# A change to a kernel

A Trainium2 kernel in raw Bass for eight cores. Each change is traced through the code before it is run; then its result is given, and at the end why.

## The inputs

From the reference program:

~~~python
kernel_name = 'mk_sandwich_d1_jaxref_1024_bd904d'
def setup_inputs(seed: int = 0):
    np.random.seed(seed)
    _w = jnp.asarray
    def _L0_attn_setup():
        import jax, jax.numpy as jnp
        import numpy as np
        B, N, E = (2, 2048, 1024)
        H, D = (16, 64)
        BASE = 10000.0
        EPS = 1e-05
        def _lrpe(x, offset=0):
            x = jax.nn.silu(x)
            b, n, h, d = x.shape
            inv_freq = BASE ** (-(jnp.arange(d // 2, dtype=jnp.float32) * 2.0) / d)
            pos = jnp.arange(n, dtype=jnp.float32) + offset
            ang = pos[:, None] * inv_freq[None, :]
            cos = jnp.cos(ang)[None, :, None, :].astype(x.dtype)
            sin = jnp.sin(ang)[None, :, None, :].astype(x.dtype)
            x1, x2 = (x[..., :d // 2], x[..., d // 2:])
            return jnp.concatenate([x1 * cos - x2 * sin, x1 * sin + x2 * cos], axis=-1)
        key = jax.random.key(seed)
        ks = jax.random.split(key, 8)
        std = 0.02
        return {'x': jax.random.normal(ks[0], (B, N, E), dtype=jnp.float32), 'Wq': jax.random.normal(ks[1], (E, E), dtype=jnp.float32) * std, 'Wk': jax.random.normal(ks[2], (E, E), dtype=jnp.float32) * std, 'Wv': jax.random.normal(ks[3], (E, E), dtype=jnp.float32) * std, 'Wo': jax.random.normal(ks[4], (E, E), dtype=jnp.float32) * std, 'Wg1': jax.random.normal(ks[5], (E, D), dtype=jnp.float32) * std, 'Wg2': jax.random.normal(ks[6], (D, E), dtype=jnp.float32) * std, 'gamma': jnp.ones((E,), dtype=jnp.float32), 'beta': jnp.zeros((E,), dtype=jnp.float32)}
    _L0_attn_in = _L0_attn_setup()
    def _L0_ffn_setup():
        import jax, jax.numpy as jnp
        import numpy as np
        B, F, D, H, E, K = (4, 2048, 1024, 2048, 8, 2)
        key = jax.random.key(seed)
        ks = jax.random.split(key, 9)
        sc = lambda k, shape, fan_in: jax.random.normal(k, shape, jnp.float32) * fan_in ** (-0.5)
        return {'x': jax.random.normal(ks[0], (B, F, D), jnp.float32), 'rw1': sc(ks[1], (D, D), D), 'rb1': jnp.zeros((D,), jnp.float32), 'rw2': sc(ks[2], (D, E), D), 'rb2': jnp.zeros((E,), jnp.float32), 'ew1': sc(ks[3], (E, D, H), D), 'eb1': jnp.zeros((E, H), jnp.float32), 'ew2': sc(ks[4], (E, H, D), H), 'eb2': jnp.zeros((E, D), jnp.float32)}
    _L0_ffn_in = _L0_ffn_setup()
    _d = {
        "L0_attn_x": _L0_attn_in["x"],
        "L0_attn_Wq": _L0_attn_in["Wq"],
        "L0_attn_Wk": _L0_attn_in["Wk"],
        "L0_attn_Wv": _L0_attn_in["Wv"],
        "L0_attn_Wo": _L0_attn_in["Wo"],
        "L0_attn_Wg1": _L0_attn_in["Wg1"],
        "L0_attn_Wg2": _L0_attn_in["Wg2"],
        "L0_attn_gamma": _L0_attn_in["gamma"],
        "L0_attn_beta": _L0_attn_in["beta"],
        "L0_ffn_rw1": _L0_ffn_in["rw1"],
        "L0_ffn_rb1": _L0_ffn_in["rb1"],
        "L0_ffn_rw2": _L0_ffn_in["rw2"],
        "L0_ffn_rb2": _L0_ffn_in["rb2"],
        "L0_ffn_ew1": _L0_ffn_in["ew1"],
        "L0_ffn_eb1": _L0_ffn_in["eb1"],
        "L0_ffn_ew2": _L0_ffn_in["ew2"],
        "L0_ffn_eb2": _L0_ffn_in["eb2"],
    }
    _x0 = _d["L0_attn_x"]
    _d["L0_attn_x"] = jax.random.normal(jax.random.fold_in(jax.random.key(seed), 1), (8, 4096, 1024), dtype=_x0.dtype)
    del _x0
    return _d
~~~

## The kernel

This version passes the check below. Parts that the changes do not touch are left out, as marked.

~~~python
import numpy as np
import ml_dtypes
from contextlib import ExitStack
import concourse.bass as bass
import concourse.mybir as mybir
from concourse.bass_utils import run_bass_kernel_spmd
F32 = mybir.dt.float32
BF16 = mybir.dt.bfloat16
U32 = mybir.dt.uint32
AF = mybir.ActivationFunctionType
ALU = mybir.AluOpType
AX = mybir.AxisListType
NB, NTOK, E = 8, 4096, 1024
H, D = 16, 64
C = 128
NCH = NTOK // C
KT = E // 128
NEXP, DH = 8, 2048
KT2 = DH // 128
EPS = 1e-5
RBASE = 10000.0
UNIT = 128
TB = 2 * UNIT
NPAIR, NSINGLE = 32, 7
NBLK = NPAIR + NSINGLE
FIRST1 = 24
NCOL = NBLK + 1
NCAST = 7
NF32 = 12
PIECE = 16
NLATE = 2 * (NEXP - NCAST) * 128 // PIECE
NPAD = TB
NROW = NEXP * NTOK + NBLK * TB
NIT = NCH + 3
GROUPS = [(4 * g, 4) for g in range(7)] + [(28, 3), (31, 1)]
NG = len(GROUPS)
NX = 7
NT = 3
NL = 8
NS = 4
NY = 12
SKIP = 4096
# ... lines 43 to 56 left out
    def __init__(self, eng, sem):
        self.eng, self.sem, self.n = eng, sem, 0
    def done(self, inst):
        inst.then_inc(self.sem, 1)
        self.n += 1
    def wait(self):
        self.eng.wait_ge(self.sem, self.n)
def transpose_order():
    uses = [("ln", 0)]
    for i in range(NIT):
        for kind, c in (("t", i - 3), ("o", i - 2), ("ln", i + 1), ("q", i), ("k", i)):
            if 0 <= c < NCH and (kind, c) != ("ln", 0):
                uses.append((kind, c))
    return {use: n + 1 for n, use in enumerate(uses)}
def group_of(c):
    return next(g for g, (first, n) in enumerate(GROUPS) if first <= c < first + n)
def r1_tiles(i):
    if i < 6:
        return None, ()
    if i >= NCH:
        return 6 + i - NCH, range(4 if i == NCH else 0, KT)
    m = (i - 6) % 4 * 2
    return (i - 6) // 4, (m, m + 1)
def logits_group(i):
    if i > NCH:
        return 6 + i - NCH - 1
    return (i - 10) // 4 if i >= 10 and (i - 10) % 4 == 0 else None
def ranks_group(i):
    return (i - 11) // 4 if i >= 11 and (i - 11) % 4 == 0 and i < NCH else None
def ranks_late(i):
    return 6 + i - NCH - 1 if i > NCH else None
def count(n, buffers):
    return len(range(n, NCH, buffers))
def halves(b):
    return (1,) if FIRST1 <= b < NBLK - 1 and b % 2 == 0 else (0, 1)
def weights_of(b):
    return 1 if b == NBLK - 1 else b % 2
def upto(b):
    return sum(len(halves(n)) for n in range(b))
def nth(b, j):
    return upto(b) + halves(b).index(j) + 1
def pairs_upto(b):
    return sum(len(halves(n)) == 2 for n in range(b))
def user_of(b, j):
    return b - 1 if j in halves(b - 1) else b - 2
def half_no(b, j):
    return nth(b, j) - 1
def sums_before(b, n):
    return len(range(n, upto(b), NS))
def fetches(b):
    return sum(3 if n < NF32 else 1 for n in range(b + 1) if weights_of(n) == weights_of(b))
def same_parity(b):
    return sum(len(halves(n)) for n in range(b % 2, b + 1, 2))
TR = transpose_order()
def build():
    nc = bass.Bass("TRN2", target_bir_lowering=False)
    dt = nc.dram_tensor
    x = dt("x", [NTOK, E], F32, kind="ExternalInput")
    Wq = dt("Wq", [E, E], F32, kind="ExternalInput")
    Wk = dt("Wk", [E, E], F32, kind="ExternalInput")
# ... lines 117 to 121 left out
    beta_fm = dt("beta_fm", [128, KT], F32, kind="ExternalInput")
    rw1 = dt("rw1", [E, E], F32, kind="ExternalInput")
    rb1_fm = dt("rb1_fm", [128, KT], F32, kind="ExternalInput")
    rw2 = dt("rw2", [E, NEXP], F32, kind="ExternalInput")
    rb2_b = dt("rb2_b", [128, NEXP], F32, kind="ExternalInput")
    ew1 = dt("ew1", [NEXP * 128 * 2, KT * DH // 2], F32, kind="ExternalInput")
    eb1_rows = dt("eb1_rows", [NEXP * 128, KT2], F32, kind="ExternalInput")
    ew2 = dt("ew2", [NEXP * 128 * 2, KT2 * E // 2], F32, kind="ExternalInput")
    eb2 = dt("eb2", [NEXP, E], F32, kind="ExternalInput")
    cosr = dt("cosr", [C, NCH * 32], F32, kind="ExternalInput")
    sinr = dt("sinr", [C, NCH * 32], F32, kind="ExternalInput")
    triu_in = dt("triu", [C, C], F32, kind="ExternalInput")
    ltri_in = dt("ltri", [C, C], F32, kind="ExternalInput")
    ident_in = dt("ident", [C, C], F32, kind="ExternalInput")
    out = dt("out", [NTOK, E], F32, kind="ExternalOutput")
    x1s = dt("x1s", [NTOK, E], F32, kind="Internal")
    ts_ = dt("ts", [NTOK + NPAD, E], BF16, kind="Internal")
    ys = dt("ys", [NTOK + NPAD, E], F32, kind="Internal")
    slots = dt("slots", [NROW, 3], F32, kind="Internal")
    w1s = dt("w1s", [NEXP * 128, KT * DH], BF16, kind="Internal")
    w2s = dt("w2s", [NEXP * 128, KT2 * E], BF16, kind="Internal")
    with ExitStack() as ctx:
        def sb(name, shape, d):
            return ctx.enter_context(nc.sbuf_tensor(name, shape, d))
        def ps(name, shape, d):
            return ctx.enter_context(nc.psum_tensor(name, shape, d))
        def sem(name):
            return ctx.enter_context(nc.semaphore(name))
        half = KT * DH
        wA = sb("wA", [128, 2 * half], BF16)
        wB = sb("wB", [128, 2 * half], BF16)
        w1b = [wA[:, 0:half], wB[:, 0:half]]
        w2b = [wA[:, half:2 * half], wB[:, half:2 * half]]
        def square(w, n):
            return w[:, n * KT * E:(n + 1) * KT * E].rearrange("p (k n) -> p k n", k=KT)
        Wq_bf, Wk_bf, Wv_bf, Wo_bf = [square(wA, n) for n in range(4)]
        rw1_bf = square(wB, 0)
        tTb = wB[:, KT * E:KT * E + 2 * KT * 512].rearrange("p (a k t) -> p a k t", a=2, k=KT)
        r1b = wB[:, half:half + KT * 512].rearrange("p (k t) -> p k t", k=KT)
        x6 = wB[:, half + KT * 512:2 * half].bitcast(F32).rearrange("p (a n) -> p a n", a=6)
        x1h = [w.bitcast(F32).rearrange("p (a n) -> p a n", a=8)
               for w in (w1b[0], w2b[0], w1b[1])]
        scr = sb("scr", [128, 34 * 1024], BF16)
        def carver():
            taken = [0]
            def take(n, d=BF16):
                o, m = taken[0], n * (2 if d == F32 else 1)
                taken[0] = o + m
                v = scr[:, o:o + m]
                return v.bitcast(F32) if d == F32 else v
            return take
        take = carver()
        lnb = take(E)
        ln1T = take(KT * C).rearrange("p (k t) -> p k t", k=KT)
        qs, ks, rt = take(E, F32), take(E, F32), take(E, F32)
        qro = take(E)
        kro = [take(E), take(E)]
# ... lines 179 to 188 left out
        cosb, sinb = [angles[:, n * NCH * 32:(n + 1) * NCH * 32].rearrange(
            "p (c d) -> p c d", c=NCH) for n in range(2)]
        xb = [x6[:, n, :] for n in range(6)] + [take(E, F32)]
        Wg1_bf = take(KT * D).rearrange("p (k n) -> p k n", k=KT)
        rtk = take(E, F32)
        room = angles
        used = [0]
        def temp(n, d=F32):
            o = used[0]
            m = n if d == F32 else n // 2
            used[0] = o + m
            return room[:, o:o + m] if d == F32 else room[:, o:o + m].bitcast(d)
        cmp = temp(NEXP * 32, BF16).rearrange("p (x i) -> p x i", x=NEXP)
        nn = temp(2 * NEXP).rearrange("p (a x) -> p a x", a=2)
        Sn = temp(NEXP)
        cum = temp(2 * NEXP).rearrange("p (a x) -> p a x", a=2)
        wgt = temp(2 * NEXP).rearrange("p (a x) -> p a x", a=2)
        m1, qq = temp(1), temp(1)
        G = temp(2 * NCOL * 8, BF16).rearrange("p (a c x) -> p a c x", a=2, x=8)
        Gn = temp(2 * NCOL * 8, BF16).rearrange("p (a c x) -> p a c x", a=2, x=8)
        es = temp(2 * NCOL).rearrange("p (a c) -> p a c", a=2)
        ss = temp(2 * NCOL).rearrange("p (a c) -> p a c", a=2)
        isS, bey, ee, vv, tt, same, wf, raw, skip, wk = [temp(NCOL) for _ in range(10)]
        fS = temp(8)
        take = carver()
        xg = [take(2 * E).rearrange("p (a n) -> p a n", a=2) for _ in range(2)]
        xT = [take(KT * TB).rearrange("p (k t) -> p k t", k=KT) for _ in range(2)]
        hT = take(KT2 * TB).rearrange("p (k t) -> p k t", k=KT2)
        yo = [take(E, F32) for _ in range(2)]
        eb2b = [take(E, F32) for _ in range(2)]
        x1x = take(5 * E, F32).rearrange("p (a n) -> p a n", a=5)
        yo += [take(E, F32) for _ in range(2)]
        take = carver()
        yt = ([take(E, F32) for _ in range(4)] +
              [w2b[1].bitcast(F32)[:, n * E:(n + 1) * E] for n in range(8)])
        x1l = take(3 * E, F32).rearrange("p (a n) -> p a n", a=3)
        def x1_of(c):
            if c < 24:
                return x1h[c // 8][:, c % 8, :], c // 8
            return (x1x[:, c - 24, :], 3) if c < 29 else (x1l[:, c - 29, :], 4)
        def y_of(c):
            return yt[c] if c < NY else x1_of(c - NY)[0]
        Wg2_bf = sb("Wg2_bf", [D, E], BF16)
        g1b = sb("g1b", [D, C], BF16)
        identbf = sb("identbf", [C, C], BF16)
        ltri = sb("ltri_sb", [C, C], BF16)
        ones128 = sb("ones128", [128, 128], BF16)
        trium = sb("trium", [C, C], F32)
        gamma_sb = sb("gamma_sb", [128, KT], F32)
        beta_sb = sb("beta_sb", [128, KT], F32)
        mhalf = sb("mhalf", [128, 1], F32)
        st = sb("st", [128, 4, 2, 6], F32)
        mv = sb("mv", [128, 4, 2], F32)
        ve = sb("ve", [128, 4, 2], F32)
        rs = sb("rs", [128, 4, 2], F32)
        nm3 = sb("nm3", [128, NCH], F32)
        X, O, A, X1 = range(4)
# ... lines 246 to 249 left out
        mx = sb("mx", [128, 4, 8], F32)
        ix = sb("ix", [128, 4, 8], U32)
        ixf = sb("ixf", [128, 4, 2], F32)
        oh = sb("oh", [128, 2, 4, NEXP], F32)
# ... lines 254 to 258 left out
        rf = sb("rf", [128, 4, 2], F32)
        ridx = sb("ridx", [128, NCH, 2], U32)
        dd = sb("dd", [128, 4], F32)
        dth = sb("dth", [128, 4], F32)
        pay = sb("pay", [128, NCH, 2, 3], F32)
        io8 = sb("io8", [128, 4, NEXP], F32)
        base8 = sb("base8", [128, 4, NEXP], F32)
# ... lines 266 to 297 left out
        x1_out = [sem(f"x1_out{n}") for n in range(NX)]
# ... lines 299 to 323 left out
        dd_done, dth_done, pay_done = sem("dd_done"), sem("dth_done"), sem("pay_done")
        m_done, rank_mm, rank_ev = sem("m_done"), sem("rank_mm"), sem("rank_ev")
        ridx_done = sem("ridx_done")
        n_mm, lists_done, table_done = sem("n_mm"), sem("lists_done"), sem("table_done")
        lst_in = [sem(f"lst_in{i}") for i in range(NL)]
        eb1_in = [sem(f"eb1_in{i}") for i in range(4)]
        eb2_in = [sem("eb2_in0"), sem("eb2_in1")]
        xg_in = [sem("xg_in0"), sem("xg_in1")]
        w1_in = [sem("w1_in0"), sem("w1_in1")]
        w2_in = [sem("w2_in0"), sem("w2_in1")]
        w1_pre, w2_pre = sem("w1_pre"), sem("w2_pre")
        xt_mm, xt_ev = sem("xt_mm"), sem("xt_ev")
        h_mm, h_ev = sem("h_mm"), sem("h_ev")
        o_mm, o_ev, base_done = sem("o_mm"), sem("o_ev"), sem("base_done")
        y_add = [sem(f"y_add{n}") for n in range(NS)]
        x1_in = [sem(f"x1_in{n}") for n in range(5)]
        y_in = [sem(f"y_in{n}") for n in range(NY)]
        fmv_done, frs_done = sem("fmv_done"), sem("frs_done")
        yn_done, ob_done = sem("yn_done"), sem("ob_done")
        o_out = [sem(f"o_out{n}") for n in range(NY)]
        def zero_y(e, q):
            rows = NTOK // 16
            e.dma_start(ys[q * rows:(q + 1) * rows, :].rearrange(
                "(p c) (a n) -> p (c a) n", c=2, a=2),
                zero[:, :].unsqueeze(1).to_broadcast([128, 4, E // 2])).then_inc(y_zero, 16)
        def prog_sync(e):
            for c in range(2):
                e.dma_start(xb[c], x[c * C:(c + 1) * C, :]).then_inc(x_in[c], 16)
            e.dma_start(cosb, cosr[:, :].rearrange("p (c d) -> p c d", c=NCH)).then_inc(tab_in, 16)
            e.dma_start(sinb, sinr[:, :].rearrange("p (c d) -> p c d", c=NCH)).then_inc(tab_in, 16)
            e.dma_start(trium[:, :], triu_in[:, :]).then_inc(misc_in, 16)
            e.dma_start(gamma_sb[:, :], gamma_fm[:, :]).then_inc(misc_in, 16)
            e.dma_start(beta_sb[:, :], beta_fm[:, :]).then_inc(misc_in, 16)
            e.dma_start(rb1_sb[:, :], rb1_fm[:, :]).then_inc(misc_in, 16)
            e.dma_start(rb2_sb[:, :], rb2_b[:, :]).then_inc(misc_in, 16)
            e.wait_ge(wv_in, 16)
            for c in range(2, NX):
                e.dma_start(xb[c], x[c * C:(c + 1) * C, :]).then_inc(x_in[c], 16)
            e.wait_ge(g_init, 2)
            sl = slots[:, :].rearrange("(p i) c -> p (i c)", i=256)
# ... lines 364 to 366 left out
            e.wait_ge(v_init, 1)
            for a in range(2):
                e.dma_start(ts_[NTOK + a * 128:NTOK + (a + 1) * 128, :], zero[:, :].bitcast(BF16)
                            ).then_inc(pad_out, 16)
                e.dma_start(ys[NTOK + a * 128:NTOK + (a + 1) * 128, :].rearrange(
                    "p (a n) -> p a n", a=2),
                    zero[:, :].unsqueeze(1).to_broadcast([128, 2, E // 2])).then_inc(pad_out, 16)
            for i in range(NIT):
                c = i - 3
                if c >= 0:
                    e.wait_ge(t_done, c + 1)
                    e.dma_start(ts_[c * C:(c + 1) * C, :], tb[c % NT]).then_inc(t_out[c % NT], 16)
                c = i - 2
                if 0 <= c < NCH:
                    e.wait_ge(x1_done, c + 1)
                    e.dma_start(x1s[c * C:(c + 1) * C, :], xb[c % NX]).then_inc(x1_out[c % NX], 16)
                c = i - 4
                n = c + NX
                if c >= 0 and n < NCH:
                    e.wait_ge(x1_out[c % NX], 16 * (c // NX + 1))
                    e.dma_start(xb[n % NX], x[n * C:(n + 1) * C, :]).then_inc(x_in[n % NX], 16)
                if i >= NIT - 5:
                    for q in range((i - NIT + 5) * 16 // 5, (i - NIT + 6) * 16 // 5):
                        zero_y(e, q)
                if i == NCH:
                    e.wait_ge(cast0_out[0], 16)
                    e.wait_ge(k_mm, NCH)
                    e.dma_start(w1b[0], w1s[0:128, :]).then_inc(w1_pre, 16)
                if i == NIT - 1:
                    e.wait_ge(cast0_out[1], 16)
                    e.wait_ge(v_mm, NCH)
                    e.wait_ge(ao_mm, NCH)
                    e.dma_start(w2b[0], w2s[0:128, :]).then_inc(w2_pre, 16)
            for n in range(NX):
                e.wait_ge(x1_out[n], 16 * count(n, NX))
            x1v = x1s[:, :].rearrange("(c p) n -> p c n", p=C)
            e.wait_ge(h_mm, KT2)
            e.dma_start(x1x, x1v[:, 24:29, :]).then_inc(x1_in[3], 16)
            e.wait_ge(h_mm, KT2 * (NBLK - 2))
            e.dma_start(x1h[0], x1v[:, 0:8, :]).then_inc(x1_in[0], 16)
            e.wait_ge(o_mm, upto(NBLK - 2))
            e.dma_start(x1h[1], x1v[:, 8:16, :]).then_inc(x1_in[1], 16)
            e.wait_ge(h_mm, KT2 * NBLK)
            e.dma_start(x1h[2], x1v[:, 16:24, :]).then_inc(x1_in[2], 16)
            for n in range(NS):
                e.wait_ge(y_add[n], 16 * sums_before(NBLK, n))
            e.wait_ge(o_mm, upto(NBLK))
            for c in range(NY):
                e.dma_start(yt[c], ys[c * C:(c + 1) * C, :]).then_inc(y_in[c], 16)
            e.dma_start(x1l, x1v[:, 29:32, :]).then_inc(x1_in[4], 16)
            for c in range(NY, NCH):
                e.wait_ge(ob_done, c - NY + 1)
                e.dma_start(y_of(c), ys[c * C:(c + 1) * C, :]).then_inc(y_in[c % NY], 16)
        def prog_gpsimd(e):
            def load(dst, src, signal):
                e.dma_start(dst, src[:, :].rearrange("(k p) n -> p k n", p=128)
                            ).then_inc(signal, 16)
            e.dma_start(identbf[:, :], ident_in[:, :]).then_inc(id_in, 16)
            load(Wq_bf, Wq, wq_in)
            load(Wk_bf, Wk, wk_in)
            load(Wv_bf, Wv, wv_in)
            load(Wg1_bf, Wg1, wg_in)
            e.dma_start(Wg2_bf[:, :], Wg2[:, :]).then_inc(wg_in, 16)
            load(Wo_bf, Wo, wo_in)
            load(rw1_bf, rw1, rw_in)
            load(rw2_bf[:, :, :], rw2, rw_in)
            e.dma_start(ltri[:, :], ltri_in[:, :]).then_inc(rw_in, 16)
            step = Steps(e, g_step)
            def rstd(kind, n, eps, nmr):
                e.wait_ge(mv_done[kind], n)
                step.done(e.tensor_scalar(ve[:, kind, 1:2], mv[:, kind, 1:2], eps, None, ALU.add))
                step.done(e.tensor_scalar(ve[:, kind, 0:1], mv[:, kind, 0:1], -1.0, None, ALU.mult))
                step.wait()
                step.done(e.tensor_tensor(rs[:, kind, 0:1], ve[:, kind, 1:2], mhalf[:, :], ALU.pow))
                step.wait()
                e.tensor_tensor(nmr, ve[:, kind, 0:1], rs[:, kind, 0:1], ALU.mult
                                ).then_inc(rs_done[kind], 1)
            step.done(e.memset(mhalf[:, :], -0.5))
            step.wait()
            rstd(X, 1, EPS, rs[:, X, 1:2])
            iu = init.bitcast(U32)
            e.iota(iu[:, :, 0], pattern=[[1, 256]], base=NTOK, channel_multiplier=0
                   ).then_inc(g_init, 1)
            e.memset(init[:, :, 1:3], 0.0).then_inc(g_init, 1)
            pu = pay[:, :, :, :].bitcast(U32)
            for k in range(2):
                e.iota(pu[:, :, k, 0], pattern=[[C, NCH]], base=0, channel_multiplier=1
# ... lines 454 to 457 left out
            for t, pattern, base, mult in (
# ... lines 459 to 473 left out
                e.iota(t, pattern=pattern, base=base, channel_multiplier=mult,
                       allow_small_or_imprecise_dtypes=True).then_inc(g_init, 1)
            e.memset(pay[:, :, 0, 2], 1.0).then_inc(g_init, 1)
            e.memset(pay[:, :, 1, 2], 0.0).then_inc(g_init, 1)
            e.memset(ones128[:, :], 1.0).then_inc(g_init, 1)
            def scatter(c):
                g = group_of(c)
                if c == 0:
                    e.wait_ge(list_out, 32)
                    e.wait_ge(g_init, 21)
                if c == GROUPS[g][0]:
                    e.wait_ge(ridx_done, g + 1)
                    e.wait_ge(pay_done, g + 1)
                for k in range(2):
                    e.indirect_dma_start(
                        slots[:, :], bass.IndirectOffsetOnAxis(ridx[:, c, k:k + 1], 0),
                        pay[:, c, k, :], None).then_inc(slot_out, 16)
            def cast(second, first, last, signal):
                dst, src = ((w1s, ew1), (w2s, ew2))[second]
                e.dma_start(dst[first:last, :],
                            src[:, :].rearrange("(r q) n -> r (q n)", q=2)[first:last, :],
                            max_dma_last_dim=8192).then_inc(signal, 16)
            for i in range(NIT):
# ... lines 497 to 499 left out
                for n in range(2 * NCAST):
                    if n * NCH // (2 * NCAST) == i:
                        m = n // 2 * 128
                        cast(n % 2, m, m + 128, cast_out if n >= 2 else cast0_out[n])
                if 12 <= i < NCH:
                    scatter(i - 12)
# ... lines 506 to 524 left out
                        e.wait_ge(x1_done, c)
                    rstd(A, c + 1, EPS, nm3[:, c:c + 1])
                c = i - 1
                if 0 <= c < NCH:
                    if c > 0:
                        e.wait_ge(oln_done, c)
                    rstd(O, c + 1, 4.0 * EPS, rs[:, O, 1:2])
                c = i - 2
                if 0 <= c < NCH:
                    if c > 0:
                        e.wait_ge(t_done, c)
                    rstd(X1, c + 1, EPS, rs[:, X1, 1:2])
            for c in range(28, NCH):
                scatter(c)
            blocks_gpsimd(e, cast)
            for q in range(NCH // 2):
                e.wait_ge(fmv_done, 2 * (q + 1))
                if q >= 2:
                    e.wait_ge(yn_done, 2 * (q - 1))
                k = slice(q % 2 * 2, q % 2 * 2 + 2)
                step.done(e.tensor_scalar(ve[:, k, 1], mv[:, k, 1], EPS, None, ALU.add))
                step.done(e.tensor_scalar(ve[:, k, 0], mv[:, k, 0], -1.0, None, ALU.mult))
                step.wait()
                step.done(e.tensor_tensor(rs[:, k, 0], ve[:, k, 1],
                                          mhalf[:, :].to_broadcast([128, 2]), ALU.pow))
                step.wait()
                step.done(e.tensor_tensor(ve[:, k, 0], ve[:, k, 0], rs[:, k, 0], ALU.mult))
                step.wait()
                e.tensor_tensor(rs[:, k, 1], ve[:, k, 0], nm3[:, 2 * q:2 * q + 2], ALU.add
                                ).then_inc(frs_done, 1)
        def blocks_gpsimd(e, cast):
            last_row, last_token = e.to_reg(NEXP * 128 - 1), e.to_reg(NTOK + NPAD - 1)
            last_expert = e.to_reg(NEXP - 1)
            def list_in(b):
                if len(halves(b)) == 2:
                    e.indirect_dma_start(
                        lst[b % NL][:, :, :].rearrange("p a c -> p (a c)"), None,
                        slots[:, :].rearrange("(r a) c -> r (a c)", a=2),
                        bass.IndirectOffsetOnAxis(lidx[:, b:b + 1], 0)).then_inc(lst_in[b % NL], 16)
                else:
                    n = (b - FIRST1) // 2
                    e.indirect_dma_start(
                        lst[b % NL][:, 1, :], None, slots[:, :],
                        bass.IndirectOffsetOnAxis(lidx1[:, n:n + 1], 0)).then_inc(lst_in[b % NL], 16)
            def tokens_in(b):
                e.wait_ge(lst_in[b % NL], 16 * (b // NL + 1))
                ids = lst[b % NL][:, :, :].bitcast(U32)
                for j in halves(b):
                    e.indirect_dma_start(
                        xg[b % 2][:, j, :], None, ts_[:, :],
                        bass.IndirectOffsetOnAxis(ids[:, j, 0:1], 0)).then_inc(xg_in[b % 2], 16)
            def bias1_in(b):
                e.indirect_dma_start(
                    eb1b[b % 4][:, :], None, eb1_rows[:, :],
                    bass.IndirectOffsetOnAxis(eidx[:, b:b + 1], 0)).then_inc(eb1_in[b % 4], 16)
            def bias2_in(b):
                e.indirect_dma_start(
                    eb2b[b % 2], None, eb2[:, :],
                    bass.IndirectOffsetOnAxis(bidx[:, b:b + 1], 0),
                    bounds_check=last_expert, oob_is_err=False).then_inc(eb2_in[b % 2], 16)
            last_half, last_cast = e.to_reg(NEXP * 128 * 2 - 1), e.to_reg(NCAST * 128 - 1)
            def weights_in(b, dst, table, signal):
                e.indirect_dma_start(
                    dst[weights_of(b)], None, table[0:NCAST * 128, :] if b < NF32 else table[:, :],
                    bass.IndirectOffsetOnAxis(widx[:, b:b + 1], 0),
                    bounds_check=last_cast if b < NF32 else last_row,
                    oob_is_err=False).then_inc(signal[weights_of(b)], 16)
            def other_in(b, dst, source, signal):
                if b >= NF32:
                    return
                e.wait_ge(signal[weights_of(b)], 16 * (fetches(b) - 2))
                for q in range(2):
                    e.indirect_dma_start(
                        dst[weights_of(b)][:, q * half // 2:(q + 1) * half // 2], None, source[:, :],
                        bass.IndirectOffsetOnAxis(widx32[:, q, b:b + 1], 0),
                        bounds_check=last_half, oob_is_err=False).then_inc(signal[weights_of(b)], 16)
            e.wait_ge(lists_done, 1)
            e.wait_ge(slot_out, 16 * 2 * NCH)
            for b in range(2):
                list_in(b)
            for n in range(NT):
                e.wait_ge(t_out[n], 16 * count(n, NT))
            e.wait_ge(pad_out, 64)
            tokens_in(0)
# ... lines 609 to 624 left out
            for n in range(NX):
                e.wait_ge(x1_out[n], 16 * count(n, NX))
            e.wait_ge(l_mm, NG)
            weights_in(1, w2b, w2s, w2_in)
            bias2_in(1)
            for b in range(NBLK):
                if b + 4 < NBLK:
                    list_in(b + 4)
                if b + 2 < NBLK:
                    if b >= 2:
                        e.wait_ge(h_ev, KT2 * (b - 1))
                    bias1_in(b + 2)
                    e.wait_ge(xt_mm, upto(b + 1))
                    e.wait_ge(base_done, upto(b + 1))
                    tokens_in(b + 2)
                    if b == 0:
                        other_in(1, w1b, ew1, w1_in)
                    other_in(b + 1, w2b, ew2, w2_in)
                    if b + 2 == NF32:
                        e.wait_ge(late_out, 16 * NLATE)
                    e.wait_ge(h_mm, KT2 * (b + 1))
                    if b + 2 < NBLK - 1:
                        weights_in(b + 2, w1b, w1s, w1_in)
                if b == NBLK - 2:
                    e.wait_ge(h_mm, KT2 * (b + 1))
                    weights_in(b + 1, w1b, w1s, w1_in)
                if b > 0:
# ... lines 652 to 657 left out
                for j in halves(b):
                    n = half_no(b, j) % NS
                    e.wait_ge(o_ev, nth(b, j))
                    e.indirect_dma_start(
                        ys[:, :], bass.IndirectOffsetOnAxis(ids[:, j, 0:1], 0), yo[n], None,
                        bounds_check=last_token, compute_op=ALU.add).then_inc(y_add[n], 16)
                if b + 2 < NBLK:
                    other_in(b + 2, w1b, ew1, w1_in)
# ... lines 666 to 674 left out
            def transposes(src, kind, c):
                n = TR[(kind, c)]
                e.wait_ge(tr_ev, n - 1)
                for j in range(KT):
                    t = e.transpose(pT[:, j, :], src[:, j * 128:(j + 1) * 128], identbf[:, :])
                t.then_inc(tr_mm, 1)
            def project(dst, lhs, w, signal):
                for nh in range(2):
                    for k in range(KT):
                        m = e.matmul(dst[:, nh * 512:(nh + 1) * 512], lhs[:, k, :],
                                     w[:, k, nh * 512:(nh + 1) * 512],
                                     start=(k == 0), stop=(k == KT - 1))
                m.then_inc(signal, 1)
            def energies(c, a):
                for j in range(4):
                    tile = 4 * a + j
                    for par in range(2):
                        rows = slice(64 * par, 64 * par + 64)
                        col = par * 512 + j * 128
                        m = e.matmul(pa[:, col:col + 128], kT[rows, tile, :], qT[rows, tile, :],
                                     start=True, stop=True)
                m.then_inc(en_mm, 1)
# ... lines 697 to 857 left out
        def logits(e, g):
            e.wait_ge(l_ev, g)
            for s in range(GROUPS[g][1]):
                for k in range(KT):
                    mm = e.matmul(pl[:, s * NEXP:(s + 1) * NEXP], r1b[:, k, s * C:(s + 1) * C],
                                  rw2_bf[:, k, :], start=(k == 0), stop=(k == KT - 1))
            mm.then_inc(l_mm, 1)
# ... lines 865 to 881 left out
        def blocks_tensor(e):
# ... lines 883 to 885 left out
            for b in range(NBLK):
# ... lines 887 to 891 left out
                e.wait_ge(w1_in[weights_of(b)], 16 * fetches(b))
                e.wait_ge(xt_ev, upto(b + 1))
                if b > 0:
                    e.wait_ge(o_ev, nth(user_of(b, 0), 0))
                cols = slice(halves(b)[0] * C, TB)
                for m in range(KT2):
# ... lines 898 to 900 left out
                    for k in range(KT):
                        mm = e.matmul(ph[m % 4][:, cols],
                                      w1b[weights_of(b)][:, k * DH + m * 128:k * DH + (m + 1) * 128],
                                      xT[b % 2][:, k, cols], start=(k == 0), stop=(k == KT - 1))
                    mm.then_inc(h_mm, 1)
                if b + 1 < NBLK:
                    tokens_t(e, b + 1)
                if b == 0:
                    e.wait_ge(w2_pre, 16)
                e.wait_ge(w2_in[weights_of(b)], 16 * fetches(b))
                e.wait_ge(h_ev, KT2 * (b + 1) - 2)
                for j in halves(b):
                    if b > 0 and j == 1:
                        e.wait_ge(o_ev, upto(b))
                    for nh in range(2):
                        for k in range(KT2):
                            if j == halves(b)[0] and nh == 0 and k == KT2 - 2:
                                e.wait_ge(h_ev, KT2 * (b + 1))
                            mm = e.matmul(po[j][:, nh * 512:(nh + 1) * 512],
                                          hT[:, k, j * C:(j + 1) * C],
                                          w2b[weights_of(b)][:, k * E + nh * 512:k * E + (nh + 1) * 512],
                                          start=(k == 0), stop=(k == KT2 - 1))
                    mm.then_inc(o_mm, 1)
        def tokens_t(e, b):
            e.wait_ge(xg_in[b % 2], 16 * same_parity(b))
            for j in halves(b):
                if b > 0:
                    e.wait_ge(xt_ev, nth(user_of(b, j), j))
                for k in range(KT):
                    t = e.transpose(pt[j][:, k, :], xg[b % 2][:, j, k * 128:(k + 1) * 128],
                                    identbf[:, :])
                t.then_inc(xt_mm, 1)
        def prog_scalar(e):
            def norm(dst, src, kind, n, signal):
                e.wait_ge(rs_done[kind], n)
                e.activation(dst, src, AF.Identity, bias=rs[:, kind, 1:2], scale=rs[:, kind, 0:1]
                             ).then_inc(signal, 1)
            def evict_t(dst, kind, c):
                e.wait_ge(tr_mm, TR[(kind, c)])
                e.copy(dst, pT[:, :, :]).then_inc(tr_ev, 1)
# ... lines 941 to 944 left out
            for i in range(NIT):
# ... lines 946 to 992 left out
                if c < NCH:
                    e.wait_ge(x_in[c % NX], 16 * (c // NX + 1))
                    if i >= 2:
                        e.wait_ge(tr_mm, TR[("o", i - 2)])
# ... lines 997 to 1023 left out
                for m in ms:
                    e.wait_ge(r1_mm, tiles + 1)
                    if m == 0:
                        if g == 0:
                            e.wait_ge(misc_in, 80)
                        e.wait_ge(l_mm, g)
                    bank = pa[:, 512:1024] if m % 2 == 0 else pa[:, 0:512]
                    n = GROUPS[g][1] * C
                    e.activation(r1b[:, m, 0:n], bank[:, 0:n], AF.Silu, bias=rb1_sb[:, m:m + 1]
                                 ).then_inc(r1_ev, 1)
                    tiles += 1
                c = i
                if c < NCH:
                    e.wait_ge(g2_mm, c + 1)
                    e.wait_ge(og_done, c)
                    e.activation(th, pc[:, :], AF.Tanh, scale=0.5).then_inc(th_done, 1)
                    evict_t(kT, "k", c)
            routed_s(e, NG - 1)
            for b in range(NBLK):
                e.wait_ge(eb1_in[b % 4], 16 * (b // 4 + 1))
                if b > 0:
                    e.wait_ge(o_mm, upto(b))
                cols = slice(halves(b)[0] * C, TB)
                for m in range(KT2):
                    e.wait_ge(h_mm, b * KT2 + m + 1)
                    e.activation(hT[:, m, cols], ph[m % 4][:, cols], AF.Silu,
                                 bias=eb1b[b % 4][:, m:m + 1]).then_inc(h_ev, 1)
            for c in range(NCH + 2):
                if c < NCH:
                    y = y_of(c)
                    e.wait_ge(frs_done, c // 2 + 1)
                    e.activation(y, y, AF.Identity, bias=rs[:, c % 4, 1:2], scale=rs[:, c % 4, 0:1]
                                 ).then_inc(yn_done, 1)
                if c >= 2:
                    n = c - 2
                    e.wait_ge(ob_done, n + 1)
                    e.dma_start(out[n * C:(n + 1) * C, :], y_of(n)).then_inc(o_out[n % NY], 16)
            for n in range(NY):
                e.wait_ge(o_out[n], 16 * ((NCH - 1 - n) // NY + 1))
        def routed_s(e, g):
            e.wait_ge(dd_done, g + 1)
            e.wait_ge(pay_done, g)
            n = GROUPS[g][1]
            e.activation(dth[:, 0:n], dd[:, 0:n], AF.Tanh, scale=0.5).then_inc(dth_done, 1)
        def rope(e, step, src, rot, dst, c, signal):
            sv = src.rearrange("p (h a d) -> p h a d", h=H, a=2)
            rv = rot.rearrange("p (h a d) -> p h a d", h=H, a=2)
            dv = dst.rearrange("p (h a d) -> p h a d", h=H, a=2)
            for a in range(2):
                step.done(e.tensor_tensor(
                    rv[:, :, a, :], sv[:, :, 1 - a, :],
                    sinb[:, c, :].unsqueeze(1).to_broadcast([128, H, 32]), ALU.mult))
            s32 = src.rearrange("p (g d) -> p g d", d=32)
            step.wait()
# ... lines 1078 to 1083 left out
        def prog_vector(e):
            step = Steps(e, v_step)
            def then(inst):
                step.done(inst)
                step.wait()
            def stats(src, kind, signal):
                for nh in range(2):
                    step.done(e.bn_stats(st[:, kind, nh, :], src[:, nh * 512:(nh + 1) * 512]))
                step.wait()
                e.bn_aggr(mv[:, kind, :], st[:, kind, :, :].rearrange("p a b -> p (a b)")
                          ).then_inc(signal, 1)
            def masks(c, a):
                e.wait_ge(en_mm, 2 * c + a + 1)
                for par in range(2):
                    e.tensor_tensor(eT[:, a, par, :, :],
                                    pa[:, par * 512:(par + 1) * 512].rearrange(
                                        "p (j t) -> p j t", j=4),
                                    trium[:, :].unsqueeze(1).to_broadcast([128, 4, C]), ALU.mult
                                    ).then_inc(mask_done, 1)
            def logits_ev(g):
                n = GROUPS[g][1]
                e.wait_ge(l_mm, g + 1)
                e.tensor_tensor(lsb[:, 0:n, :], pl[:, 0:n * NEXP].rearrange("p (s x) -> p s x", s=n),
                                rb2_sb[:, :].unsqueeze(1).to_broadcast([128, n, NEXP]), ALU.add
                                ).then_inc(l_ev, 1)
# ... lines 1109 to 1136 left out
            def ranks_ev(g):
                n = GROUPS[g][1]
                e.wait_ge(rank_mm, g + 1)
                e.tensor_tensor(tmp[:, 0:n, :], prk[:, 0:n * NEXP].rearrange("p (s x) -> p s x", s=n),
                                base8[:, 0:n, :], ALU.add).then_inc(rank_ev, 1)
# ... lines 1142 to 1240 left out
            def tokens_ev(b):
                if b >= 2:
                    e.wait_ge(h_mm, KT2 * (b - 1))
                for j in halves(b):
                    e.wait_ge(xt_mm, nth(b, j))
                    e.tensor_copy(xT[b % 2][:, :, j * C:(j + 1) * C], pt[j]).then_inc(xt_ev, 1)
            def blocks():
                for b in range(NBLK):
                    if b == 0:
                        tokens_ev(0)
                    e.wait_ge(lst_in[b % NL], 16 * (b // NL + 1))
                    e.wait_ge(xg_in[b % 2], 16 * same_parity(b))
                    e.wait_ge(eb2_in[b % 2], 16 * (b // 2 + 1))
                    for j in halves(b):
                        h = half_no(b, j)
                        if h >= NS:
                            e.wait_ge(y_add[h % NS], 16 * (h // NS))
                        then(e.tensor_scalar(yo[h % NS], eb2b[b % 2], lst[b % NL][:, j, 1:2], None,
                                             ALU.mult))
                        e.scalar_tensor_tensor(yo[h % NS], xg[b % 2][:, j, :],
                                               lst[b % NL][:, j, 2:3], yo[h % NS],
                                               ALU.mult, ALU.add).then_inc(base_done, 1)
                    if b + 1 < NBLK:
                        tokens_ev(b + 1)
                    for j in halves(b):
                        sums = yo[half_no(b, j) % NS]
                        e.wait_ge(o_mm, nth(b, j))
                        e.wait_ge(base_done, nth(b, j))
                        e.scalar_tensor_tensor(sums, po[j][:, :], lst[b % NL][:, j, 1:2], sums,
                                               ALU.mult, ALU.add).then_inc(o_ev, 1)
# ... lines 1271 to 1277 left out
            for i in range(NIT):
                c = i + 1
                if c < NCH:
                    e.wait_ge(x_in[c % NX], 16 * (c // NX + 1))
                    e.wait_ge(rs_done[X], c)
                    stats(xb[c % NX], X, mv_done[X])
# ... lines 1284 to 1313 left out
                if 0 <= c < NCH:
# ... lines 1315 to 1322 left out
                    e.wait_ge(rs_done[O], c)
                    stats(og, O, mv_done[O])
                c = i - 2
                if 0 <= c < NCH:
                    xc = xb[c % NX]
                    e.wait_ge(rs_done[A], c + 1)
                    e.scalar_tensor_tensor(xc, pb[:, :], rs[:, A, 0:1], xc, ALU.mult, ALU.add
                                           ).then_inc(x1_done, 1)
                    e.wait_ge(x1_done, c + 1)
                    e.wait_ge(rs_done[X1], c)
                    stats(xc, X1, mv_done[X1])
                g = logits_group(i)
                if g is not None and i < NCH:
                    choices(g)
                g = ranks_group(i)
                if g is not None:
                    places(g)
                g = ranks_late(i)
                if g is not None:
                    ranks_ev(g)
                    places(g)
            logits_ev(NG - 1)
            choices(NG - 1)
            ranks_ev(NG - 1)
            places(NG - 1)
            e.wait_ge(rank_mm, NG)
            step.wait()
            e.tensor_tensor(carry[:, :], carry[:, :], Ms[:, :], ALU.add).then_inc(m_done, 1)
            block_table()
            blocks()
            for c in range(NCH + 4):
                if c < NCH:
                    e.wait_ge(y_in[c % NY], 16 * (c // NY + 1))
                    if c >= 4:
                        e.wait_ge(frs_done, c // 2 - 1)
                    stats(y_of(c), c % 4, fmv_done)
                if c >= 4:
                    n = c - 4
                    y = y_of(n)
                    x1c, load = x1_of(n)
                    e.wait_ge(yn_done, n + 1)
                    e.wait_ge(x1_in[load], 16)
                    e.tensor_tensor(y, y, x1c, ALU.add).then_inc(ob_done, 1)
        with nc.Block() as block:
            block.sync(prog_sync)
            block.gpsimd(prog_gpsimd)
            block.vector(prog_vector)
            block.scalar(prog_scalar)
            block.tensor(prog_tensor)
    return nc
_NC_CACHE = None
def _get_nc():
    global _NC_CACHE
    if _NC_CACHE is None:
        _NC_CACHE = build()
    return _NC_CACHE
def kernel(**inputs):
    cos_rep, sin_rep, triu, ident = _host_tables()
# ... lines 1381 to 1384 left out
    base = {
# ... lines 1386 to 1393 left out
        "ew1": by_partition(g["L0_ffn_ew1"]).reshape(NEXP * 128 * 2, -1),
        "eb1_rows": f32(g["L0_ffn_eb1"].reshape(NEXP, KT2, 128).transpose(0, 2, 1)
                        .reshape(NEXP * 128, KT2)),
        "ew2": by_partition(g["L0_ffn_ew2"]).reshape(NEXP * 128 * 2, -1),
        "eb2": g["L0_ffn_eb2"],
# ... lines 1399 to 1413 left out
~~~

## The check

Each version is built for the chip and then run in the instruction-level simulator with its race detector on. The run must end, and the outputs must be finite and agree with the reference within bounds. A version can fail by a data race, a semaphore race, a deadlock, NaN or inf, wrong values, a read of memory that it has not written, or a refusal by the build. The simulator fills memory that was never written with NaN and refuses most reads of bytes that still belong to an earlier tile.

## Change 1, to the kernel above

~~~diff
--- before.py
+++ after.py
@@ -134,7 +134,6 @@
     ltri_in = dt("ltri", [C, C], F32, kind="ExternalInput")
     ident_in = dt("ident", [C, C], F32, kind="ExternalInput")
     out = dt("out", [NTOK, E], F32, kind="ExternalOutput")
-    x1s = dt("x1s", [NTOK, E], F32, kind="Internal")
     ts_ = dt("ts", [NTOK + NPAD, E], BF16, kind="Internal")
     ys = dt("ys", [NTOK + NPAD, E], F32, kind="Internal")
     slots = dt("slots", [NROW, 3], F32, kind="Internal")
@@ -159,8 +158,7 @@
         tTb = wB[:, KT * E:KT * E + 2 * KT * 512].rearrange("p (a k t) -> p a k t", a=2, k=KT)
         r1b = wB[:, half:half + KT * 512].rearrange("p (k t) -> p k t", k=KT)
         x6 = wB[:, half + KT * 512:2 * half].bitcast(F32).rearrange("p (a n) -> p a n", a=6)
-        x1h = [w.bitcast(F32).rearrange("p (a n) -> p a n", a=8)
-               for w in (w1b[0], w2b[0], w1b[1])]
+        yt = [w.bitcast(F32)[:, n * E:(n + 1) * E] for w in (wA, wB) for n in range(16)]
         scr = sb("scr", [128, 34 * 1024], BF16)
         def carver():
             taken = [0]
@@ -216,18 +214,7 @@
         hT = take(KT2 * TB).rearrange("p (k t) -> p k t", k=KT2)
         yo = [take(E, F32) for _ in range(2)]
         eb2b = [take(E, F32) for _ in range(2)]
-        x1x = take(5 * E, F32).rearrange("p (a n) -> p a n", a=5)
         yo += [take(E, F32) for _ in range(2)]
-        take = carver()
-        yt = ([take(E, F32) for _ in range(4)] +
-              [w2b[1].bitcast(F32)[:, n * E:(n + 1) * E] for n in range(8)])
-        x1l = take(3 * E, F32).rearrange("p (a n) -> p a n", a=3)
-        def x1_of(c):
-            if c < 24:
-                return x1h[c // 8][:, c % 8, :], c // 8
-            return (x1x[:, c - 24, :], 3) if c < 29 else (x1l[:, c - 29, :], 4)
-        def y_of(c):
-            return yt[c] if c < NY else x1_of(c - NY)[0]
         Wg2_bf = sb("Wg2_bf", [D, E], BF16)
         g1b = sb("g1b", [D, C], BF16)
         identbf = sb("identbf", [C, C], BF16)
@@ -336,10 +323,9 @@
         h_mm, h_ev = sem("h_mm"), sem("h_ev")
         o_mm, o_ev, base_done = sem("o_mm"), sem("o_ev"), sem("base_done")
         y_add = [sem(f"y_add{n}") for n in range(NS)]
-        x1_in = [sem(f"x1_in{n}") for n in range(5)]
         y_in = [sem(f"y_in{n}") for n in range(NY)]
         fmv_done, frs_done = sem("fmv_done"), sem("frs_done")
-        yn_done, ob_done = sem("yn_done"), sem("ob_done")
+        yn_done = sem("yn_done")
         o_out = [sem(f"o_out{n}") for n in range(NY)]
         def zero_y(e, q):
             rows = NTOK // 16
@@ -379,7 +365,7 @@
                 c = i - 2
                 if 0 <= c < NCH:
                     e.wait_ge(x1_done, c + 1)
-                    e.dma_start(x1s[c * C:(c + 1) * C, :], xb[c % NX]).then_inc(x1_out[c % NX], 16)
+                    e.dma_start(out[c * C:(c + 1) * C, :], xb[c % NX]).then_inc(x1_out[c % NX], 16)
                 c = i - 4
                 n = c + NX
                 if c >= 0 and n < NCH:
@@ -397,26 +383,13 @@
                     e.wait_ge(v_mm, NCH)
                     e.wait_ge(ao_mm, NCH)
                     e.dma_start(w2b[0], w2s[0:128, :]).then_inc(w2_pre, 16)
-            for n in range(NX):
-                e.wait_ge(x1_out[n], 16 * count(n, NX))
-            x1v = x1s[:, :].rearrange("(c p) n -> p c n", p=C)
-            e.wait_ge(h_mm, KT2)
-            e.dma_start(x1x, x1v[:, 24:29, :]).then_inc(x1_in[3], 16)
-            e.wait_ge(h_mm, KT2 * (NBLK - 2))
-            e.dma_start(x1h[0], x1v[:, 0:8, :]).then_inc(x1_in[0], 16)
-            e.wait_ge(o_mm, upto(NBLK - 2))
-            e.dma_start(x1h[1], x1v[:, 8:16, :]).then_inc(x1_in[1], 16)
-            e.wait_ge(h_mm, KT2 * NBLK)
-            e.dma_start(x1h[2], x1v[:, 16:24, :]).then_inc(x1_in[2], 16)
             for n in range(NS):
                 e.wait_ge(y_add[n], 16 * sums_before(NBLK, n))
             e.wait_ge(o_mm, upto(NBLK))
-            for c in range(NY):
-                e.dma_start(yt[c], ys[c * C:(c + 1) * C, :]).then_inc(y_in[c], 16)
-            e.dma_start(x1l, x1v[:, 29:32, :]).then_inc(x1_in[4], 16)
-            for c in range(NY, NCH):
-                e.wait_ge(ob_done, c - NY + 1)
-                e.dma_start(y_of(c), ys[c * C:(c + 1) * C, :]).then_inc(y_in[c % NY], 16)
+            for c in range(NCH):
+                if c >= NY:
+                    e.wait_ge(fmv_done, c - NY + 1)
+                e.dma_start(yt[c], ys[c * C:(c + 1) * C, :]).then_inc(y_in[c % NY], 16)
         def prog_gpsimd(e):
             def load(dst, src, signal):
                 e.dma_start(dst, src[:, :].rearrange("(k p) n -> p k n", p=128)
@@ -537,6 +510,13 @@
             for c in range(28, NCH):
                 scatter(c)
             blocks_gpsimd(e, cast)
+            token = pay[:, :, :, :].bitcast(U32)
+            last_out = e.to_reg(NTOK - 1)
+            def add_out(c):
+                e.wait_ge(yn_done, c + 1)
+                e.indirect_dma_start(
+                    out[:, :], bass.IndirectOffsetOnAxis(token[:, c, 0, 0:1], 0), yt[c], None,
+                    bounds_check=last_out, compute_op=ALU.add).then_inc(o_out[c % NY], 16)
             for q in range(NCH // 2):
                 e.wait_ge(fmv_done, 2 * (q + 1))
                 if q >= 2:
@@ -552,6 +532,13 @@
                 step.wait()
                 e.tensor_tensor(rs[:, k, 1], ve[:, k, 0], nm3[:, 2 * q:2 * q + 2], ALU.add
                                 ).then_inc(frs_done, 1)
+                if q >= 2:
+                    add_out(2 * q - 4)
+                    add_out(2 * q - 3)
+            for c in range(NCH - 4, NCH):
+                add_out(c)
+            for n in range(NY):
+                e.wait_ge(o_out[n], 16 * ((NCH - 1 - n) // NY + 1))
         def blocks_gpsimd(e, cast):
             last_row, last_token = e.to_reg(NEXP * 128 - 1), e.to_reg(NTOK + NPAD - 1)
             last_expert = e.to_reg(NEXP - 1)
@@ -1048,18 +1035,10 @@
                     e.wait_ge(h_mm, b * KT2 + m + 1)
                     e.activation(hT[:, m, cols], ph[m % 4][:, cols], AF.Silu,
                                  bias=eb1b[b % 4][:, m:m + 1]).then_inc(h_ev, 1)
-            for c in range(NCH + 2):
-                if c < NCH:
-                    y = y_of(c)
-                    e.wait_ge(frs_done, c // 2 + 1)
-                    e.activation(y, y, AF.Identity, bias=rs[:, c % 4, 1:2], scale=rs[:, c % 4, 0:1]
-                                 ).then_inc(yn_done, 1)
-                if c >= 2:
-                    n = c - 2
-                    e.wait_ge(ob_done, n + 1)
-                    e.dma_start(out[n * C:(n + 1) * C, :], y_of(n)).then_inc(o_out[n % NY], 16)
-            for n in range(NY):
-                e.wait_ge(o_out[n], 16 * ((NCH - 1 - n) // NY + 1))
+            for c in range(NCH):
+                e.wait_ge(frs_done, c // 2 + 1)
+                e.activation(yt[c], yt[c], AF.Identity, bias=rs[:, c % 4, 1:2],
+                             scale=rs[:, c % 4, 0:1]).then_inc(yn_done, 1)
         def routed_s(e, g):
             e.wait_ge(dd_done, g + 1)
             e.wait_ge(pay_done, g)
@@ -1350,19 +1329,11 @@
             e.tensor_tensor(carry[:, :], carry[:, :], Ms[:, :], ALU.add).then_inc(m_done, 1)
             block_table()
             blocks()
-            for c in range(NCH + 4):
-                if c < NCH:
-                    e.wait_ge(y_in[c % NY], 16 * (c // NY + 1))
-                    if c >= 4:
-                        e.wait_ge(frs_done, c // 2 - 1)
-                    stats(y_of(c), c % 4, fmv_done)
+            for c in range(NCH):
+                e.wait_ge(y_in[c % NY], 16 * (c // NY + 1))
                 if c >= 4:
-                    n = c - 4
-                    y = y_of(n)
-                    x1c, load = x1_of(n)
-                    e.wait_ge(yn_done, n + 1)
-                    e.wait_ge(x1_in[load], 16)
-                    e.tensor_tensor(y, y, x1c, ALU.add).then_inc(ob_done, 1)
+                    e.wait_ge(frs_done, c // 2 - 1)
+                stats(yt[c], c % 4, fmv_done)
         with nc.Block() as block:
             block.sync(prog_sync)
             block.gpsimd(prog_gpsimd)
~~~

### Trace

1. The diff, hunk by hunk.
- `x1s` goes; the attention sum gets no DRAM tensor of its own.
- `x1h` goes; `yt` becomes 32 fp32 tiles, 16 over `wA` and 16 over `wB`.
- `x1x`, the old `yt`, `x1l`, `x1_of` and `y_of` go; `yo[2]` and `yo[3]` move down in `scr`.
- Semaphores `x1_in` and `ob_done` go.
- Sync stores x1 into `out`, and signals `x1_out` as before.
- Sync loses its tail x1 loads and `x1_out` waits; all 32 `ys` loads go to `yt[c]`, paced by `fmv_done`.
- GpSimd gains `add_out`: an accumulating scatter of `yt[c]` into `out`, indexed by `pay`, signalling `o_out`.
- ScalarE keeps only the normalisation; VectorE keeps only the statistics.

2. Shapes of `yt`. `half = KT * DH = 16384`, so `wA` holds 32768 bf16 elements, which is 16384 fp32. Sixteen tiles of `E = 1024` fill it exactly, and two tensors give 32 tiles for `NCH = 32`. In the comprehension `w` is the outer loop, so `yt[0]` to `yt[15]` lie in `wA` and the rest in `wB`. No tile is used twice. `w.bitcast(F32)` is called on the tensor itself, while most printed uses slice first; `init.bitcast(U32)` has the unsliced form, but the declaration of `init` is left out. Whether the tensor object takes that call cannot be proved from the printed lines, so a small build risk stays.

3. Position of the moved `yo`. `xg` takes 4096 bf16 elements, `xT` 4096, `hT` 4096, the first `yo` pair 4096, `eb2b` 4096. The new pair therefore covers 20480 to 24576; before, `x1x` covered 20480 to 30720. Can an attention-phase buffer there still be live when VectorE first writes `yo[2]`? The names at those offsets are partly left out. That first write is for block 1, since `half_no(1, 0) = 2`. VectorE has by then passed `o_mm >= 1` and `o_mm >= 2` in block 0, and TensorE issued those matmuls after block 0's 16 `h_mm` ones. The old x1x load needed `h_mm >= 16` and the `x1_out` totals. VectorE also passes `eb2_in[1] >= 16`, signalled by `bias2_in(1)`, which follows GpSimd's waits on every `x1_out` and, earlier, on every `t_out`. The new writer is thus at least as late as the old one in everything the old one waited for.

4. Overwriting the weights. Sync waits `e.wait_ge(o_mm, upto(NBLK))` before the first load into `yt`. TensorE matmuls complete in program order, as the Trainium skill's TensorE page says, so the last output matmul implies that all reads of `w1b` and `w2b` are over. Could a weight DMA still be landing? TensorE waited `w1_in` and `w2_in` to `16 * fetches(b)` for blocks 37 and 38, the last of each parity: 38 is the singleton with `weights_of = 1`, and 37 also gives 1; the last block with 0 is 36. Block 36's waits cover `wA`, block 38's cover `wB`. Nothing is fetched after those.

5. The removed `x1_out` waits on sync. `xb[0..5]` lie in the upper part of `wB`, and stores read them. GpSimd waits all the totals before `weights_in(1, w2b, ...)`; that fetch reaches TensorE through `w2_in`, and sync through `o_mm`. The chain closes for `yt[16..31]`. Other readers of the attention buffers precede `l_mm >= NG` or the TensorE stream.

6. `ys` loads. Sync still waits each `y_add[n]` to `16 * sums_before(NBLK, n)`, so every accumulate into `ys` has landed. Trips: c=0 to 11 issue at once on twelve semaphores. c=12 waits `fmv_done >= 1`, meaning VectorE's statistics of chunk 0 ended, after its wait `y_in[0] >= 16`; only then can `y_in[0]` move toward 32. c=31 waits `fmv_done >= 20`, and chunk 19 shares its semaphore 7. No partial counts mix.

7. Statistics and normalisation. VectorE at c=4 waits `frs_done >= 1`, so pair 0 has been read from `mv`; at c=31 it waits 14, which covers the pair 26, 27 that shares slots 2 and 3. GpSimd at q=2 waits `yn_done >= 4`, at least the 2 that slot reuse needs: the printed expression is `2 * (q - 1)`, giving 2 at q=2. Correction: the value is 2, and pair 0 (chunks 0 and 1) is what used those `rs` slots, so 2 suffices. At q=15 it is 28, covering chunks 26 and 27. ScalarE writes `yt[c]` in place after `frs_done`, hence after the statistics read it.

8. Does the new wait on GpSimd close a cycle? At q=2 `add_out(0)` and `add_out(1)` need `yn_done` 1 and 2, already passed. At q=15 `add_out(27)` needs 28, likewise passed. After the loop chunks 28 to 31 need up to 32; ScalarE needs `frs_done >= 16`, which q=15 has signalled. Sync depends only on `fmv_done`. Every wait points to earlier work.

9. The scatter's index. `pay` column 0 is written by `e.iota(pu[:, :, k, 0], pattern=[[C, NCH]], base=0, channel_multiplier=1`, so `token[p, c, 0, 0] = 128c + p`. The largest is 4095, equal to `last_out`. `scatter(0)` waits `g_init >= 21`, and the payload's `pay_done` is also waited. `places` is left out; printed lines use column 0 as the token id, which requires it to stay so. Indices are unique within each DMA, as the skill's DMA page requires, and chunks name disjoint rows.

10. Accumulating onto `out`. The DMA page warns that a write landing between an accumulate's read and its write is lost. The plain x1 stores are the only other writers of `out`; GpSimd waits `16 * count(n, NX)` for all seven `x1_out`, long before `add_out(0)`. Source rows are `yt[c]` after `yn_done >= c + 1`, fp32 into fp32 and issued from GpSimd, where accumulate is allowed. The form matches the `ys` scatter, an SBUF fp32 view with `bounds_check` and `compute_op`.

11. Completion. `o_out[0]` receives chunks 0, 12, 24: total 48, and its only wait is `16 * (31 // 12 + 1) = 48`. `o_out[11]` gets 11 and 23: 32, and `20 // 12 + 1 = 2` gives 32. Only full totals are waited, so sharing is harmless. ScalarE's old stores and their waits went together with `ob_done`.

12. Value. Before: normalised y plus x1, then stored. Now: x1 stored, y added in DRAM. `nm3` is still folded into `rs[:, k, 1]`. The sum has the same terms.

13. Weighing. No certain fault was met. What remains is the build accepting `bitcast` on the whole tensor, and the left-out lines. The riskiest new access is the accumulate into `out`, closed by GpSimd's `e.wait_ge(x1_out[n], 16 * count(n, NX))`. The forecast is a pass.

Verdict before the run: it passes the check (chance of passing: 83 in 100).

### Result

The version passed the check. It also gave the right result on a Trainium2 chip.

## Why change 1 passed

A near version failed with a semaphore race:

~~~text
SemaphoreRace: SP (I-287) increments semaphore 223:y_in0 from 16 to 32 and is not ordered after DVE (I-5834)'s wait for it >= 16, which can be met by SP (I-275) (incremented it to 16) and also by this update: on hardware the wait may pass after either.
~~~

From that version to this one:

~~~diff
--- before.py
+++ after.py
@@ -135,5 +135,4 @@
     ident_in = dt("ident", [C, C], F32, kind="ExternalInput")
     out = dt("out", [NTOK, E], F32, kind="ExternalOutput")
-    x1s = dt("x1s", [NTOK, E], F32, kind="Internal")
     ts_ = dt("ts", [NTOK + NPAD, E], BF16, kind="Internal")
     ys = dt("ys", [NTOK + NPAD, E], F32, kind="Internal")
@@ -325,8 +324,7 @@
         o_mm, o_ev, base_done = sem("o_mm"), sem("o_ev"), sem("base_done")
         y_add = [sem(f"y_add{n}") for n in range(NS)]
-        x1_in = [sem(f"x1_in{n}") for n in range(5)]
         y_in = [sem(f"y_in{n}") for n in range(NY)]
         fmv_done, frs_done = sem("fmv_done"), sem("frs_done")
-        yn_done, ob_done = sem("yn_done"), sem("ob_done")
+        yn_done = sem("yn_done")
         o_out = [sem(f"o_out{n}") for n in range(NY)]
         def zero_y(e, q):
@@ -390,4 +388,6 @@
             e.wait_ge(o_mm, upto(NBLK))
             for c in range(NCH):
+                if c >= NY:
+                    e.wait_ge(fmv_done, c - NY + 1)
                 e.dma_start(yt[c], ys[c * C:(c + 1) * C, :]).then_inc(y_in[c % NY], 16)
         def prog_gpsimd(e):
~~~

The change keeps all 32 `ys` loads on the same twelve `y_in` semaphores, but removes `ob_done`, which paced them. Chunks 0, 12 and 24 share `y_in[0]`. That sharing was the easiest place for it to break. The line that keeps it right is `e.wait_ge(fmv_done, c - NY + 1)`, under `if c >= NY:`. Sync cannot issue chunk 12 until VectorE has finished chunk 0's statistics, and VectorE starts those only after its wait for `y_in[0]` at 16.

The near version lacks those two lines. SP I-275 and I-287 are twelve apart, which fits chunks 0 and 12. The message says I-287's increment from 16 to 32 is not ordered after DVE I-5834's wait for 16, so either load can meet that wait.

The deciding rule fits the message: an increment that a wait does not count, but that could also satisfy it, must be ordered after that wait or after the increments that the wait counts. The Trainium skill's DMA page gives the hardware reason. A DMA's increments of 1 arrive from up to 16 engines independently, so two loads in flight on one semaphore can mix partial counts.

In the kernel before the change, `e.wait_ge(ob_done, c - NY + 1)` gave the same protection. The change removes `ob_done`, so a replacement was needed. The passing version also ran correctly on a chip; no chip run of the near version is shown.

The trace in hindsight. Step 6 decided it: chunk 12 waits `fmv_done >= 1`, and chunk 31 waits 20, which covers chunk 19 on the same `y_in[7]`.

Step 4 is false in "38 is the singleton": `halves(38)` is `(0, 1)`, and the seven one-half blocks are 24, 26, up to 36. The weight argument still holds, since `weights_of(38)` is 1.

Step 7 is false in "waits yn_done >= 4": at q=2, `2 * (q - 1)` is 2, as the step itself then corrects.

The result settles step 2's doubt: the build accepts `w.bitcast(F32)` on the whole tensor. Step 3 rested on left-out buffer names at the moved `yo`, and step 9 on `places`, which is left out; the pass shows no fault there.

To carry over. When a change removes the semaphore that paced reuse of DMA completion semaphores, check that each later load on a shared semaphore is still issued only after the consumer has passed its wait for the earlier load, or after the earlier load's full increment.
